# A change to a kernel

A Trainium2 kernel in raw Bass. Each change is traced through the code before it is run; then its result is given, and at the end why.

## The inputs

From the reference program:

~~~python
kernel_name = 'mk_metaformer_d1_conv_nhwc128_2ec4f1'
~~~

The reference program's inputs, by name, type and shape:

~~~text
x: float32 [4, 32, 128, 128]
L0_conv_key_w: float32 [1, 16, 16, 9, 2]
L0_conv_key_skip_w: float32 [1, 16]
L0_conv_key_skip_b: float32 [16]
L0_conv_query_w: float32 [1, 16, 16, 9, 2]
L0_conv_query_skip_w: float32 [1, 16]
L0_conv_query_skip_b: float32 [16]
L0_conv_value_w: float32 [1, 16, 16, 9, 2]
L0_conv_value_skip_w: float32 [1, 16]
L0_conv_value_skip_b: float32 [16]
L0_conv_proj_w: float32 [16, 1, 32, 17, 2]
L0_conv_proj_skip_w: float32 [16, 1]
L0_conv_proj_skip_b: float32 [1]
L0_conv_norm1_g: float32 [1]
L0_conv_norm1_b: float32 [1]
L0_conv_attn_norm_g: float32 [1]
L0_conv_attn_norm_b: float32 [1]
L0_conv_norm2_g: float32 [1]
L0_conv_norm2_b: float32 [1]
L0_conv_mixer_w1: float32 [1, 1, 32, 17, 2]
L0_conv_mixer_skip_w1: float32 [1, 1]
L0_conv_mixer_skip_b1: float32 [1]
L0_conv_mixer_norm_g1: float32 [1]
L0_conv_mixer_norm_b1: float32 [1]
L0_conv_mixer_w2: float32 [1, 1, 32, 17, 2]
L0_conv_mixer_skip_w2: float32 [1, 1]
L0_conv_mixer_skip_b2: float32 [1]
L0_conv_mixer_norm_g2: float32 [1]
L0_conv_mixer_norm_b2: float32 [1]
L0_conv_mixer_out_g: float32 [1]
L0_conv_mixer_out_b: float32 [1]
L0_ffn_W: float32 [128, 128]
L0_ffn_V: float32 [128, 128]
L0_ffn_gamma: float32 [128]
L0_ffn_beta: float32 [128]
~~~

## The kernel

This version passes the check below. Parts that the changes do not touch are left out, as marked.

~~~python
from contextlib import ExitStack
import numpy as np
import concourse.bass as bass
from concourse import mybir
F32 = mybir.dt.float32
I32 = mybir.dt.int32
ALU = mybir.AluOpType
ACT = mybir.ActivationFunctionType
AX = mybir.AxisListType
NT, H, W = 128, 128, 128
NB, TB = 4, 32
NH, HG = 16, 4
MH, MW = 32, 16
MODES = MW * 2 * MH
LH, LW = 16, 8
NF = 65
PIX = H * W
LN_C_EPS, EPS = 1e-6, 1e-5
XC = 8
XR = H // XC
LN_POOL = 9
G4 = NT // 4
# ... lines 23 to 27 left out
MIX_RING = 5
MIX_ACT = 4
LAG_LN, LAG_TR, LAG_MV, LAG_W, LAG_WX, LAG_BN = 6, 7, 8, 9, 10, 12
STEPS, BURN = 16, 8
GUESS = 0.5
Q = H // STEPS
CHUNKS = TB * Q
GR = NB
TOL = 1e-5
FUNCS = [("c", 0), ("c", 32)] + [("c", k) for k in range(1, 32)] + [("s", k) for k in range(1, 33)]
ROWS = [("c", k) for k in range(33)] + [("s", k) for k in range(1, 33)]
SCALARS = ["norm1_g", "attn_norm_g", "attn_norm_b", "norm2_g", "norm2_b", "mixer_norm_g1",
           "mixer_norm_b1", "mixer_norm_g2", "mixer_out_g", "mixer_out_b", "mixer_skip_w1",
           "mixer_skip_b1", "mixer_skip_w2"]
ROW_AT = {n: (i, 1) for i, n in enumerate(SCALARS)}
for _i, _n in enumerate(["query_skip_w", "key_skip_w", "value_skip_w", "proj_skip_w"]):
    ROW_AT[_n] = (len(SCALARS) + NH * _i, NH)
ROW_W = len(SCALARS) + 4 * NH
ROW_AT["mixer_w1"] = (ROW_W, MH * 17 * 2)
ROW_AT["mixer_w2"] = (ROW_W + MH * 17 * 2, MH * 17 * 2)
ROW_N = ROW_W + 2 * MH * 17 * 2
def constants():
    n = np.arange(128)
    def func(f, k):
        a = 2 * np.pi * n * k / 128
        return np.cos(a) if f == "c" else np.sin(a)
    half = np.array([2 ** -0.5 if f == "c" and k in (0, 32) else 1 for f, k in FUNCS])
    basis = np.stack([func(f, k) * (2 ** -0.5 if (f, k) == ("c", 0) else 1) for f, k in ROWS], 1) / 128
    gram = np.stack([func(f, k) for f, k in FUNCS[:64]], 1) / 128 * half[:64] * 16
    edge = np.zeros((128, 2, 64))
    for i, (f, k) in enumerate(FUNCS[:64]):
        edge[:, 0, i] = func(f, k) * half[i]
        edge[:, 1, i] = {"c": 1, "s": -1}[f] * func("s" if f == "c" else "c", k) * half[i]
    edge = edge.reshape(128, 128) / 128 * (8 * 2 ** 0.5)
    h = np.concatenate([np.arange(16), np.arange(-16, 0)])
# ... lines 63 to 94 left out
CONST, CONST_AT = constants()
def metaformer(nc, t, out):
# ... lines 97 to 100 left out
    with ctx:
        def sb(name, shape, dt=F32):
            return ctx.enter_context(nc.sbuf_tensor(name, shape, dt))
        def sem(name):
            return ctx.enter_context(nc.semaphore(name))
        PS = ctx.enter_context(nc.psum_tensor("PS", [128, 8, 512], F32))
        CST = sb("CST", [128, CONST.shape[1]])
        def const(name):
            a, n = CONST_AT[name]
            return CST[:, a:a + n]
# ... lines 111 to 113 left out
        def const_on(name, n):
            a = CONST_AT[name][0]
            return CST[:, a:a + n]
# ... lines 117 to 121 left out
        SML = sb("SML", [128, 2624])
        FLAG = sb("FLAG", [1, 1], I32)
        def flat(a):
            n = 1
            for k in a.shape:
                n *= k
            names = "abcde"[:len(a.shape)]
            v = a.rearrange(" ".join(names) + " -> (" + " ".join(names) + ")") if len(names) > 1 else a
            return v.unsqueeze(0)
        x_t = BIG1[:, :].rearrange("t (h w) -> t h w", w=W)
# ... lines 132 to 159 left out
        PRM = BIG3[:, 12544:12544 + ROW_N]
# ... lines 161 to 177 left out
        PROD_AT = [(BIG2, 8192), (BIG2, 9728), (BIG3, 10336), (BIG3, 2144),
                   (BIG2, 6144), (BIG2, 11264), (BIG2, 12800), (BIG2, 14336)]
        def prod(n):
            tile, a = PROD_AT[n % 8]
            return tile[:, a:a + 1536].rearrange("p (w k h) -> p w k h", k=3, h=MH)
        x_mix = BIG3[:, 5632:5632 + 512 * MIX_RING].rearrange("t (k w h) -> t k w h", k=MIX_RING, h=H)
        zt = BIG3[0:64, 0:4096].rearrange("k (t p) -> k t p", p=32)
        ta1 = BIG3[:, 4096:8192].rearrange("k (g n) -> k g n", n=H)
# ... lines 186 to 199 left out
        def wx(g):
            v = BIG3[:, :].rearrange("d (b h t) -> d b h t", b=NB, t=TB)
            return v[:, 4 * g // TB, :, 4 * g % TB:4 * g % TB + 4]
# ... lines 203 to 223 left out
        def s(name):
            if name not in scn:
                scn[name] = len(scn)
                assert len(scn) <= 54
            return sc[:, scn[name]:scn[name] + 1]
        def prm(name):
            a, n = ROW_AT[name]
            return PRM[:, a:a + n]
        def modes(a):
            return a.rearrange("t (w v h) -> t w v h", v=2, h=MH)
        z3_1 = BIG3[:, 4096:5632].rearrange("t (w k h) -> t w k h", k=3, h=MH)
        z3_2 = BIG3[:, 9216:10752].rearrange("t (w k h) -> t w k h", k=3, h=MH)
        wy_rows = nc.dram_tensor("wy_rows", [NH, 3 * MW * MH], F32).ap()
        xn_tok = nc.dram_tensor("xn_rows", [NT, H, W], F32).ap()
        xn_row = xn_tok.rearrange("t h w -> h t w")
        sems = {}
        def S(name):
            if name not in sems:
                sems[name] = sem(name)
            return sems[name]
        def bank(k):
            return PS[:, k, :]
# ... lines 246 to 252 left out
        def four(x, n):
            u, j = n // 2, n % 2
            return x[:, 8 * u:8 * u + 8, :].rearrange("h (a j t) w -> h a j (t w)", a=2, j=2)[:, :, j, :]
        def four_at(n):
            t = 8 * (n // 2) + 2 * (n % 2)
            return [t, t + 1, t + 4, t + 5]
        def columns(g):
            return x_t[:, :, 4 * g:4 * g + 4].rearrange("t h w -> t w h")
        def halves(k):
            return bank(k).rearrange("h (a x) -> h a x", a=2)
        def emptied(e, name, n):
            if (n + 1) // 2:
                e.wait_ge(S(name + "_act"), (n + 1) // 2)
            if n // 2:
                e.wait_ge(S(name + "_dve"), n // 2)
        def empty(e, name, n0, n1, move):
            act = e is scalar_engine
            for n in range(n0, n1):
                if (n % 2 == 0) == act:
                    e.wait_ge(S(name + "_filled"), n + 1)
                    move(e, n).then_inc(S(name + ("_act" if act else "_dve")), 1)
        def copy(e, o, i):
            return e.activation(o, i, ACT.Copy) if e is scalar_engine else e.tensor_copy(o, i)
        def move_rs(e, n):
            k = P1_N[n]
            return copy(e, rs[:, :, P1_T * n:P1_T * n + k],
                        PS[:, n % 4, 0:NF * k].rearrange("w (t f) -> w f t", f=NF))
        def mode_parts():
            v = PS[:, 4:6, :].rearrange("t a (k s v w) -> t s w v (a k)", k=8, s=2, v=2)
            yield slice(0, 16), v[:, 0]
            yield slice(31, 16, -1), v[:, 1, :, :, 1:16]
            yield slice(16, 17), v[:, 1, :, :, 0:1]
        def move_rx(e, n):
            return copy(e, rx[:, 4 * n:4 * n + 4, :].rearrange("f j t -> f (j t)"), bank(n % 4))
        def move_zt(base):
            return lambda e, n: copy(e, zt[:, :, 4 * n:4 * n + 4],
                                     PS[0:64, base + n % 4, :].rearrange("k (p t) -> k t p", p=4))
        def move_ta(ta, base):
            return lambda e, n: copy(e, ta[:, 4 * n:4 * n + 4, :].rearrange("k g n -> k (g n)"),
                                     bank(base + n % 4))
        def move_p2(e, n):
            k = P2_N[n]
            return copy(e, p2[:, :, P2_T * n:P2_T * n + k],
                        PS[:, 6 + n % 2, 0:33 * k].rearrange("w (t f) -> w f t", f=33))
        def move_lnw(e, n):
            return copy(e, ln_w[:, n % 2].rearrange("w (h t) -> w t h", t=4),
                        bank(n % 2).rearrange("w (t h) -> w t h", t=4))
        def at(states, g, j):
            return states[:, :, bass.ds(j, 1), TB * g:TB * g + TB]
        def start(g):
            return start_a[:, :, TB * g:TB * g + TB].unsqueeze(2)
        def sums(g, dj):
            return PS[:, g + GR * dj, 0:Q * TB].rearrange("d (q j t) -> d q j t", q=Q, t=TB)
        def unrolled(n, turn):
            for i in range(1, n):
                turn(i)
        def recur(e, sweep, starts=None, judge=None):
            def looped(n, turn):
                with e.Fori(1, n) as i:
                    turn(i)
# ... lines 313 to 328 left out
        scalar_engine = nc.scalar
        small = ctx.enter_context(nc.allow_non_contiguous_dma("weights' columns"))
        block = ctx.enter_context(nc.Block())
        @block.sync
        def _(sp):
            n = CONST_AT["edge"][0]
            sp.dma_start(CST[:, 0:n], t["const"][:, 0:n]).then_inc(S("basis_in"), 16)
            for c in range(XC):
                tokens = slice(XR * c, XR * c + XR)
                sp.dma_start(x_h[:, tokens, :], x_row[:, tokens, :]).then_inc(S(f"x_in{c}"), 16)
# ... lines 339 to 349 left out
            sp.dma_start(s("beta"), t["beta"].unsqueeze(1)).then_inc(S("w_in"), 16)
            for c in range(XC):
                sp.wait_ge(S("ln_act"), c + 1)
                sp.wait_ge(S("ln_pool"), c + 1)
# ... lines 354 to 372 left out
            sp.wait_ge(S("s_filled"), 1)
            for c in range(XC):
                sp.wait_ge(S(f"xn_out{c}"), 16)
            for c in range(XC):
                rows = slice(XR * c, XR * c + XR)
                sp.dma_start(x_t[:, rows, :], xn_tok[:, rows, :]).then_inc(S("xt_in"), 16)
            sp.wait_ge(S("ma"), 1)
            for g in range(G4):
                if g >= 3:
                    sp.wait_ge(S("xa"), g - 2)
                sp.dma_start(stage[:, g % 3, :, :],
                             x_row[:, 4 * g:4 * g + 4, :]).then_inc(S(f"stage_in{g % 3}"), 16)
            for g in range(G4):
                sp.wait_ge(S("result"), g + 1)
                sp.dma_start(out_row[:, 4 * g:4 * g + 4, :],
                             a0[:, 4 * g:4 * g + 4, :]).then_inc(S("stored"), 16)
            sp.wait_ge(S("stored"), 16 * G4)
        SMALL_IN = 10
        @block.gpsimd
        def _(pool):
            seq = [0]
            def link(ins):
                seq[0] += 1
                ins.then_inc(S("pool_seq"), 1)
                pool.wait_ge(S("pool_seq"), seq[0])
            for c in range(XC):
                if c == XC - 2:
                    pool.wait_ge(S("w_in"), 16 * SMALL_IN)
                    for k, (wt, part) in enumerate(((w_qry, 0), (w_qry, 1), (w_key, 0), (w_key, 1))):
                        last = pool.tensor_copy(qk_c[:, k, :, :], wt[:, :, 1:9, part].rearrange("n h w -> n w h"))
                    last.then_inc(S("qk_c"), 1)
                pool.wait_ge(S("ln_coef"), c + 1)
                for n in range(XR * c, XR * c + LN_POOL):
                    last = pool.tensor_scalar(x_h[:, n, :], x_h[:, n, :], ln_r[:, n:n + 1],
                                              ln_b[:, n:n + 1], ALU.mult, ALU.add)
                last.then_inc(S("ln_pool"), 1)
            pool.memset(gf, 0.0).then_inc(S("gf_zero"), 1)
            wv, ps = wcp[:, 1952:1953], wcp[:, 1953:1954]
            lows = [slice(0, 8), slice(24, 32)]
            def b(part, lo=None, w=MW):
                v = w_proj[:, :, 1:1 + w, part] if lo is None else w_proj[:, lo, 1:1 + w, part]
                return v.rearrange("n h w -> n w h")
            def a(part, k):
                return w_val[:, 8 * k:8 * k + 8, 1:9, part].rearrange("n h w -> n w h")
            for part in range(2):
                link(pool.tensor_scalar(wy[:, :, 1 + part, :], b(part), wv, None, ALU.mult))
            for k, lo in enumerate(lows):
                tk = wtmp[:, 0:LW, 8 * k:8 * k + 8]
                for part, (p, q, op) in ((0, (0, 0, ALU.add)), (0, (1, 1, ALU.subtract)),
                                      (1, (0, 1, ALU.add)), (1, (1, 0, ALU.add))):
                    o = wy[:, 0:LW, 1 + part, lo]
                    link(pool.tensor_tensor(tk, b(p, lo, LW), a(q, k), ALU.mult))
                    link(pool.tensor_tensor(o, o, tk, op))
                for part in range(2):
                    o = wy[:, 0:LW, 1 + part, lo]
                    link(pool.tensor_scalar(tk, a(part, k), ps, None, ALU.mult))
                    pool.tensor_tensor(o, o, tk, ALU.add).then_inc(S("wy"), 1)
                    pool.wait_ge(S("wy"), 2 * k + part + 1)
            wy_re, wy_im = wy[:, :, 1, :], wy[:, :, 2, :]
            link(pool.tensor_tensor(wy[:, :, 0, :], wy_re, wy_im, ALU.add))
            pool.tensor_scalar(wy[:, :, 0, :], wy[:, :, 0, :], -1.0, None, ALU.mult).then_inc(S("wy3"), 1)
            pool.tensor_tensor(wy_im, wy_im, wy_re, ALU.subtract).then_inc(S("wy3"), 1)
            pool.wait_ge(S("prod"), NH)
            pool.wait_ge(S("xt_in"), 16 * XC)
            for g in range(32):
                if g % MIX_ACT != MIX_ACT - 1:
                    if g >= MIX_RING:
                        pool.wait_ge(S("mix_filled"), g + 1 - MIX_RING)
                    pool.tensor_copy(x_mix[:, g % MIX_RING], columns(g)).then_inc(S("x_mix_pool"), 1)
            pool.wait_ge(S("kap"), 1)
            pool.wait_ge(S("a0"), 32)
            pool.wait_ge(S("mix_filled"), 32)
            for g in range(G4):
                v = slice(4 * g, 4 * g + 4)
                pool.tensor_tensor(m1[:, v, :], a0[:, v, :], kap[:, v].unsqueeze(2).to_broadcast([128, 4, W]),
                                   ALU.mult).then_inc(S("ka0"), 1)
            pool.wait_ge(S("ka0"), 32)
            for g in range(G4):
                pool.wait_ge(S(f"stage_in{g % 3}"), 16 * (g // 3 + 1))
                v = a0[:, 4 * g:4 * g + 4, :]
                pool.tensor_tensor(v, v, stage[:, g % 3, :, :], ALU.add).then_inc(S("xa"), 1)
            pool.wait_ge(S("xa"), G4)
            pool.wait_ge(S("bet"), 1)
            for i in range(G4 + 1):
                if i >= 7 and i % 4 == 3:
                    pool.wait_ge(S("ln2_coef"), (i - 3) // 4)
                if i < G4:
                    v = slice(4 * i, 4 * i + 4)
                    pool.tensor_tensor(m1[:, v, :], m1[:, v, :], bet[:, v].unsqueeze(2).to_broadcast([128, 4, W]),
                                       ALU.mult).then_inc(S("bm1"), 1)
                if i:
                    v = slice(4 * i - 4, 4 * i)
                    pool.wait_ge(S("bm1"), i)
                    pool.tensor_tensor(a0[:, v, :], a0[:, v, :], m1[:, v, :], ALU.add).then_inc(S("xm"), 1)
            pool.wait_ge(S("g0"), 1)
            pool.wait_ge(S("ln2_act"), G4)
            pool.wait_ge(S("ln2_dve"), LN2_DVE[-1])
            for g in range(G4):
                v = slice(4 * g, 4 * g + 4)
                pool.tensor_tensor(a0[:, v, :], a0[:, v, :], g0[:, v].unsqueeze(2).to_broadcast([128, 4, W]),
                                   ALU.add).then_inc(S("x1_g0"), 1)
        @block.tensor
        def _(pe):
            def mm(o, l, rhs, start=True, stop=True, **k):
                return pe.matmul(o, l, rhs, start=start, stop=stop, **k)
            def tr(o, i):
                n = i.partition_size() if callable(i.partition_size) else i.partition_size
                return pe.matmul(o, i, ident[0:n, 0:n], is_transpose=True, start=True, stop=True)
            def gram(b, q0, q1):
                tb = slice(TB * b, TB * b + TB)
                for q in range(q0, q1):
                    for j in range(4):
                        v = x_h[:, tb, 4 * q + j]
                        last = mm(PS[TB * j:TB * j + TB, 7, tb], v, v, q == 0, q == W // 4 - 1, skip_group_check=True)
                if q1 == W // 4:
                    last.then_inc(S("gram"), 1)
            pe.wait_ge(S("basis_in"), 16)
            for c in range(XC):
                pe.wait_ge(S("ln_act"), c + 1)
                pe.wait_ge(S("ln_pool"), c + 1)
                for n in range(XR * c, XR * c + XR):
                    g, j = n // P1_T, n % P1_T
                    if j == 0 and g >= 4:
                        pe.wait_ge(S("rs"), g - 3)
                    last = mm(PS[:, g % 4, NF * j:NF * j + P1_MOVE], x_h[:, n, :], basis_on)
                    if j == P1_N[g] - 1:
                        last.then_inc(S("rs_filled"), 1)
                if c >= 2:
                    gram((c - 2) // 2, 16 * (c % 2), 16 * (c % 2) + 16)
                if c == XC - 2:
                    pe.wait_ge(S("w_in"), 16 * SMALL_IN)
                    pe.wait_ge(S("qk_c"), 1)
# ... lines 505 to 530 left out
            def low_gram(j0, j1):
                for j in range(j0, j1):
                    f = rx[0:64 if j == 0 else 128, j, :]
                    mm(PS[:, 7, 128:256], f, f, j == 0, False)
            low_gram(0, 14)
# ... lines 536 to 548 left out
                    tb = slice(TB * b, TB * b + TB)
                    last = mm(PS[tb, 5, :], xlow_t[:, part, tb], u[:, :, tb], n == 0, n == 3,
                              skip_group_check=True)
            last.then_inc(S("s_filled"), 1)
            def attend(hg):
                pe.wait_ge(S("prod"), HG * (hg + 1))
                for a in range(2):
                    for k in range(2):
                        for b in range(NB):
                            tb = slice(TB * b, TB * b + TB)
                            v = prod(4 * hg + b)[:, 8 * k:8 * k + 8]
                            rhs = v[:, :, 0::2, :] if a else v[:, :, 1:2, :].to_broadcast([128, 8, 2, MH])
                            last = mm(PS[tb, 2 + k, :], prob_t[:, hg, tb], rhs, hg == 0 and a == 0,
                                      hg == 3 and a == 1, skip_group_check=True)
                return last
            gram(3, 0, 32)
            pe.wait_ge(S("prob"), 1)
            for k in range(4):
                last = tr(PS[:, 4, 128 * k:128 * k + 128], prob[:, 4 * k:4 * k + 4, :])
            last.then_inc(S("pt_filled"), 1)
            pe.wait_ge(S("prob_t"), 1)
            pe.wait_ge(S("gx"), 1)
            for b in range(NB):
                tb = slice(TB * b, TB * b + TB)
                last = mm(PS[tb, 6, 256:288], fold, gx[:, tb])
            last.then_inc(S("gf_filled"), 1)
            attend(0).then_inc(S("prod_used"), 1)
            pe.wait_ge(S("gf"), 1)
            pe.wait_ge(S("cbd"), 1)
            tr(PS[:, 6, 0:128], cbd).then_inc(S("c_filled"), 1)
            attend(1).then_inc(S("prod_used"), 1)
            pe.wait_ge(S("cft"), 1)
            tr(PS[:, 6, 128:256], cft)
            mm(PS[:, 6, 256:384], cft, gf).then_inc(S("k1_filled"), 1)
            for k in range(2):
                last = mm(bank(k), cft, t0[:, 512 * k:512 * k + 512])
            last.then_inc(S("cx_filled"), 1)
            attend(2).then_inc(S("prod_used"), 1)
            attend(3)
            mm(PS[0:1, 6, 0:1], ones[0:1, 0:1], ones[0:1, 0:1]).then_inc(S("y_filled"), 1)
            pe.wait_ge(S("dg"), 1)
            mm(PS[:, 6, 384:512], ones, dg).then_inc(S("bc_filled"), 1)
            def transposes(i, z3, n, zb):
                if n % 4 == 0:
                    pe.wait_ge(S(f"z3_{i}"), n // 4 + 1)
                for p in range(4 * n, 4 * n + 4):
                    part, w = p // 16, p % 16
                    last = tr(PS[0:64, zb + n % 4, 128 * (p % 4):128 * (p % 4) + 128], z3[:, w, 1 - part:3 - part, :])
                last.then_inc(S(f"zt{i}_filled"), 1)
            def rows(i, ta, tb):
                for n in range(8):
                    if n >= 4:
                        emptied(pe, f"ta{i}", n - 3)
                    for g in range(4 * n, 4 * n + 4):
                        last = mm(PS[:, tb + n % 4, 128 * (g % 4):128 * (g % 4) + 128],
                                  zt[:, 4 * g:4 * g + 4, :], fr[0:64, :])
                    last.then_inc(S(f"ta{i}_filled"), 1)
            pe.wait_ge(S("acft"), 1)
            for g in range(32):
                if g >= 4:
                    pe.wait_ge(S("a0"), g - 3)
                if g % MIX_ACT == MIX_ACT - 1:
                    pe.wait_ge(S("x_mix_act"), (g + 1) // MIX_ACT)
                else:
                    pe.wait_ge(S("x_mix_pool"), g + 1 - (g + 1) // MIX_ACT)
                for w in range(4):
                    last = mm(PS[:, 4 + g % 4, 128 * w:128 * w + 128], x_mix[:, g % MIX_RING, w, :], acft)
                last.then_inc(S("mix_filled"), 1)
                if g == 3:
                    pe.wait_ge(S("kap_dg"), 1)
                    mm(PS[:, 3, 0:128], ones, dg).then_inc(S("kap_filled"), 1)
                if g >= 24:
                    n = g - 24
                    if n == 0:
                        pe.wait_ge(S("kap"), 1)
                    if n >= 4:
                        pe.wait_ge(S("zt1"), n - 3)
                    transposes(1, z3_1, n, 0)
            pe.wait_ge(S("zt1"), 8)
            rows(1, ta1, 0)
            emptied(pe, "ta1", 8)
            pe.wait_ge(S("a0"), 32)
            def pair(u, ta, banks, filled):
                for a in range(2):
                    for j in range(2):
                        rows = slice(64 * j, 64 * j + 64)
                        last = mm(PS[:, banks[j], 256 * a:256 * a + 256], ta[rows, 2 * u + a, :],
                                  block_w[rows, 256 * j:256 * j + 256])
                        if a:
                            last.then_inc(S(filled), 1)
            for turn in range(0, G4 + LAG_P2, 4):
                for u in range(turn // 2, min(turn // 2 + 2, G4 // 2)):
                    if u >= 3:
                        pe.wait_ge(S("u_sum"), 2 * u - 4)
                    pair(u, ta1, [2 * u % 6, (2 * u + 1) % 6], "b1_filled")
                for g in range(max(turn - LAG_P2, 0), min(turn - LAG_P2 + 4, G4)):
                    n, j = 4 * g // P2_T, 4 * g % P2_T
                    if j == 0 and n >= 2:
                        pe.wait_ge(S("p2"), n - 1)
                    pe.wait_ge(S("m1"), 2 * (g // 2) + 2)
                    for k in range(4):
                        a = 33 * (j + k)
                        last = mm(PS[:, 6 + n % 2, a:a + P2_MOVE], m1[:, 4 * g + k, :], basis17_on)
                    if j + 4 == P2_N[n]:
                        last.then_inc(S("p2_filled"), 1)
            pe.wait_ge(S("p2"), len(P2_N))
            pe.wait_ge(S("u_sum"), G4)
            for k, (bk, a) in X1_AT.items():
                n = 68 if 0 < k < 16 else 34
                o, fn = PS[:, bk, a:a + n], p2[:, k, :]
                cos = col_modes[:, 0:34].unsqueeze(1).to_broadcast([128, n // 34, 34])
                last = mm(o, fn, cos, True, k == 0)
                if k:
                    sin = col_modes[:, 34:102] if k < 16 else col_modes[:, 68:102]
                    last = mm(o, p2[:, 16 + k, :], sin, False, True)
                if k in (7, 14, 16):
                    last.then_inc(S("x1_filled"), 1)
                if k == 7:
                    pe.wait_ge(S("rowsq"), 1)
                    mm(PS[:, 3, 0:1], dg, ones[:, 0:1]).then_inc(S("sq_filled"), 1)
            def skip_factors(n):
                if n == 4:
                    pe.wait_ge(S("dg2"), 1)
                    mm(PS[:, 3, 128:256], ones, dg)
                    pe.wait_ge(S("z0"), 1)
                    tr(PS[0:64, 3, 256:384], z0).then_inc(S("z0t_filled"), 1)
                if n == 7:
                    pe.wait_ge(S("z0t"), 1)
                    mm(PS[:, 3, 384:512], fr[0:64, :], z0t).then_inc(S("g0_filled"), 1)
# ... lines 678 to 709 left out
            def sweep(n, k0, j0, turns):
                for dj in range(0 if j0 == 0 else 1, 2):
                    for g in range(GR):
                        if dj:
                            pe.wait_ge(S("state"), GR * k0 + g + 1)
                        else:
                            pe.wait_ge(S("start"), n * GR + (g + 1))
                        mm(sums(g, dj), v_t, at(y_s, g, j0) if dj else start(g)).then_inc(S("vy"), 1)
                def turn(i):
                    for dj in range(2):
                        for g in range(GR):
                            pe.wait_ge(S("state"), i * (2 * GR) + (GR * (k0 + dj) + g + 1 - GR))
                            mm(sums(g, dj), v_t, at(y_s, g, i * 2 + (j0 + dj - 1))).then_inc(S("vy"), 1)
                turns((STEPS - j0) // 2, turn)
            def judge(p):
                pe.wait_ge(S("gap"), 1)
                tr(PS[0:1, 0, 0:128], s("gap")).then_inc(S("gap_filled"), 1)
# ... lines 727 to 735 left out
        def _(act):
            def load_table(function):
                act.activation(sc[0:1, 59:60], ident[0:1, 0:1], function)
            roots = [0]
            def root(o, i):
                roots[0] += 1
                act.wait_ge(S("root_of"), roots[0])
                act.activation(o, i, ACT.Sqrt).then_inc(S("root"), 1)
            def spectra(c):
                for n in range(len(P1_N)):
                    if (P1_T * n + P1_N[n] - 1) // XR == c:
                        act.wait_ge(S("rs_filled"), n + 1)
                        move_rs(act, n).then_inc(S("rs"), 1)
            for c in range(XC):
                root(ln_r[:, XR * c:XR * c + XR], ln_tmp[:, c % 2, :])
                act.wait_ge(S("ln_coef"), c + 1)
# ... lines 752 to 760 left out
            act.activation(v_t, PS[:, 5, 128:256], ACT.Copy).then_inc(S("wt"), 1)
            spectra(XC - 1)
            root(s("s1"), s("rt"))
            for c in (4, 5):
# ... lines 765 to 801 left out
            act.activation(ztmp, ma, ACT.Square, accum_out=s("p_ma")).then_inc(S("p_ma"), 1)
            def mix_columns(g):
                act.activation(x_mix[:, g % MIX_RING], columns(g), ACT.Copy).then_inc(S("x_mix_act"), 1)
            act.wait_ge(S("xt_in"), 16 * XC)
            mix_columns(MIX_ACT - 1)
            root(s("al"), s("rt"))
            root(s("rm"), s("rt"))
            for g in range(32):
# ... lines 810 to 812 left out
                if g == 14:
                    root(s("r1"), s("rt"))
                act.wait_ge(S("mix_filled"), g + 1)
                act.activation(a0[:, :, 4 * g:4 * g + 4],
                               PS[:, 4 + g % 4, :].rearrange("h (w t) -> h t w", w=4), ACT.Copy).then_inc(S("a0"), 1)
                if g % MIX_ACT == MIX_ACT - 1 and g + MIX_ACT < 32:
                    mix_columns(g + MIX_ACT)
            load_table(ACT.Gelu)
            empty(act, "ta1", 0, 8, move_ta(ta1, 0))
# ... lines 822 to 841 left out
            for i in range(G4 + LAG_WX):
                if i % 4 == 1 and 0 <= i // 4 - 1 < XC:
                    c = i // 4 - 1
                    root(ln_r[:, XR * c:XR * c + XR], ln_tmp[:, c % 2, :])
# ... lines 846 to 866 left out
            def sweep(n, k0, j0, turns):
                for dj in range(2):
                    for g in range(GR):
                        if j0 and dj == 0:
                            act.activation(at(y_s, g, j0), wx_step[:, g, :, j0:j0 + 1, :], ACT.Sigmoid,
                                           scale=s("bs"), bias=s("bb_guess")).then_inc(S("state"), 1)
                        else:
                            act.wait_ge(S("vy_wx"), GR * (k0 + dj - 1) + g + 1)
                            act.activation(at(y_s, g, j0 + dj), sums(g, dj), ACT.Sigmoid,
                                           bias=s("bb")).then_inc(S("state"), 1)
                def turn(i):
                    for dj in range(2):
                        for g in range(GR):
                            act.wait_ge(S("vy_wx"), i * (2 * GR) + (GR * (k0 + dj - 1) + g + 1))
                            act.activation(at(y_s, g, i * 2 + (j0 + dj)), sums(g, dj),
                                           ACT.Sigmoid, bias=s("bb")).then_inc(S("state"), 1)
# ... lines 883 to 885 left out
        def _(dve):
            seq = [0]
            def link(ins):
                seq[0] += 1
                ins.then_inc(S("dve_seq"), 1)
                dve.wait_ge(S("dve_seq"), seq[0])
            TT, TS, STT = dve.tensor_tensor, dve.tensor_scalar, dve.scalar_tensor_tensor
            roots = [0]
            def ask_root(i, eps):
                TS(s("rt"), i, eps, None, ALU.add).then_inc(S("root_of"), 1)
            def inv_root(o, i, eps, times=None):
                ask_root(i, eps)
                take_root(o, times)
            def take_root(o, times=None):
                roots[0] += 1
                dve.wait_ge(S("root"), roots[0])
                link(dve.reciprocal(o, o))
                if times is not None:
                    link(TT(o, o, times, ALU.mult))
            def ln_rows(c, src, rows):
                for row in rows:
                    last = dve.bn_stats(ln_st[:, c % 2, row, :], src[:, XR * c + row, :])
                return last
            def ln_moments(c, src, rows, eps, keep):
                st = ln_st[:, c % 2]
                link(ln_rows(c, src, rows))
                d, m, dd, v = ln_tmp[:, 4, :], ln_tmp[:, 2 + c % 2, :], ln_tmp[:, 5, :], ln_tmp[:, 6, :]
                TT(m, st[:, :, 1], st[:, :, 4], ALU.add)
                TT(v, st[:, :, 2], st[:, :, 5], ALU.add)
                link(TT(d, st[:, :, 1], st[:, :, 4], ALU.subtract))
                TS(v, v, 1.0 / W, None, ALU.mult)
                link(STT(dd, d, 0.25, d, ALU.mult, ALU.mult))
                keep = keep[:, XR * c:XR * c + XR] if keep is not None else d
                link(TT(keep, dd, v, ALU.add))
                TS(ln_tmp[:, c % 2, :], keep, eps, None, ALU.add).then_inc(S("root_of"), 1)
            def ln_coefs(c, done):
                roots[0] += 1
                dve.wait_ge(S("root"), roots[0])
                rs, b = ln_r[:, XR * c:XR * c + XR], ln_b[:, XR * c:XR * c + XR]
                link(dve.reciprocal(rs, rs))
                STT(b, ln_tmp[:, 2 + c % 2, :], -0.5, rs, ALU.mult, ALU.mult).then_inc(S(done), 1)
                dve.wait_ge(S(done), c + 1)
            dve.wait_ge(S("x_in0"), 16)
            ln_moments(0, x_h, range(XR), LN_C_EPS, row_var)
            for c in range(XC):
                if c + 1 < XC:
                    dve.wait_ge(S(f"x_in{c + 1}"), 16)
                    ln_moments(c + 1, x_h, range(XR), LN_C_EPS, row_var)
                ln_coefs(c, "ln_coef")
            link(TT(row_var, row_var, ln_r, ALU.mult))
            TT(row_var, row_var, ln_r, ALU.mult).then_inc(S("vr"), 1)
            dve.wait_ge(S("wt"), 1)
            wq, wk = prm("query_skip_w"), prm("key_skip_w")
            TT(wqk, wq, wk, ALU.mult)
            TT(aqk[:, 0, :], aqk[:, 0, :], wq, ALU.add)
            TT(pswv, prm("proj_skip_w"), prm("value_skip_w"), ALU.mult)
            link(TT(aqk[:, 2, :], aqk[:, 2, :], wk, ALU.add))
            for part, (p, q, op) in enumerate((((0, 2), (1, 3), ALU.add), ((0, 3), (1, 2), ALU.subtract))):
                link(TT(mqk[:, part, :], aqk[:, p[0], :], aqk[:, p[1], :], ALU.mult))
                link(TT(mqt, aqk[:, q[0], :], aqk[:, q[1], :], ALU.mult))
                link(TT(mqk[:, part, :], mqk[:, part, :], mqt, op))
            link(TT(mqk[:, 0, :], mqk[:, 0, :], wqk, ALU.subtract))
            link(TS(mqk[:, :, :], mqk[:, :, :], 128.0, None, ALU.mult))
            link(TS(mqn, mqk[:, 1, :], -1.0, None, ALU.mult))
            dve.wait_ge(S("v0_filled"), 1)
            link(TS(s("v0"), PS[:, 6, 0:1], 1.0 / H, None, ALU.mult))
            dve.wait_ge(S("prm"), 16 * len(ROW_AT))
            inv_root(s("s1"), s("v0"), EPS, prm("norm1_g"))
            dve.tensor_copy(s("x0"), s("s1")).then_inc(S("s1"), 1)
            for c in (4, 5):
                dve.wait_ge(S(f"xn_out{c}"), 16)
            dve.wait_ge(S("gram"), 3)
            empty(dve, "rx", 0, 8, move_rx)
            dve.wait_ge(S("edge_t_filled"), 1)
            dve.tensor_copy(edge_t, PS[0:64, 6, 384:512]).then_inc(S("edge_t"), 1)
            dve.wait_ge(S("ts"), 2)
            for part in range(2):
                for k, lo in enumerate((slice(0, 8), slice(24, 32))):
                    last = dve.tensor_copy(xlow[:, part, :, 8 * k:8 * k + 8], ts[:, 0:LW, 2 - 2 * part, lo])
            last.then_inc(S("xlow"), 1)
            TT(ts[:, :, 1, :], ts[:, :, 0, :], ts[:, :, 2, :], ALU.add).then_inc(S("ts"), 1)
            dve.wait_ge(S("xlow_filled"), 1)
            dve.tensor_copy(xlow_t.rearrange("m v t -> m (v t)"), PS[:, 6, 0:256]).then_inc(S("m_low"), 1)
            dve.wait_ge(S("m_low"), 1)
            mb = mqk[:, 0, :].unsqueeze(2).to_broadcast([128, NH, NT])
            xb = [xlow_t[:, k, :].unsqueeze(1).to_broadcast([128, NH, NT]) for k in range(2)]
            TT(u_rr, mb, xb[0], ALU.mult).then_inc(S("u_dve"), 1)
            TT(u_ri, mb, xb[1], ALU.mult).then_inc(S("u_dve"), 1)
            mb = mqk[:, 1, :].unsqueeze(2).to_broadcast([128, NH, NT])
            TT(u_ir, mb, xb[0], ALU.mult).then_inc(S("u_dve"), 1)
            dve.wait_ge(S("g_filled"), 1)
            TS(g_s, PS[:, 7, 128:128 + NT], s("s1"), None, ALU.mult).then_inc(S("g_s"), 1)
            dve.wait_ge(S("g_t_filled"), 1)
            dve.memset(cbd, 0.0)
            for b in range(NB):
                tb = slice(TB * b, TB * b + TB)
                last = TS(g_c[tb, :], PS[tb, 6, 384 + TB * b:384 + TB * b + TB], sc[tb, scn["s1"]:scn["s1"] + 1],
                          None, ALU.mult)
            link(last)
            link(TT(stmp, wqk.unsqueeze(2).to_broadcast([128, NH, TB]),
                    g_c.unsqueeze(1).to_broadcast([128, NH, TB]), ALU.mult))
            dve.wait_ge(S("s_filled"), 1)
            link(TT(scr, stmp, PS[:, 5, :].rearrange("t (n s) -> t n s", s=TB), ALU.add))
            link(dve.tensor_reduce(smax, scr, AX.X, ALU.max))
            TT(scr, scr, smax.unsqueeze(2).to_broadcast([128, NH, TB]), ALU.subtract).then_inc(S("s_shift"), 1)
            def products(hg, b0=0, b1=NB):
                if hg >= 2:
                    dve.wait_ge(S("prod_used"), hg - 1)
                for b in range(b0, b1):
                    TT(prod(4 * hg + b), xrep[:, b], wr[:, hg], ALU.mult).then_inc(S("prod"), 1)
            dve.wait_ge(S("rep"), 16 * 32)
            products(0, 0, 1)
            dve.wait_ge(S("s_exp"), 1)
            link(dve.tensor_reduce(ssum, prob, AX.X, ALU.add))
            link(dve.reciprocal(ssum, ssum))
            TT(prob, prob, ssum.unsqueeze(2).to_broadcast([128, NH, TB]), ALU.mult).then_inc(S("prob"), 1)
            dve.wait_ge(S("prob"), 1)
            products(0, 1)
            link(TT(stmp, prob, pswv.unsqueeze(2).to_broadcast([128, NH, TB]), ALU.mult))
            link(dve.tensor_reduce(c32, stmp.rearrange("t n s -> t s n"), AX.X, ALU.add))
            for b in range(NB):
                tb = slice(TB * b, TB * b + TB)
                last = dve.tensor_copy(cbd[tb, tb], c32[tb, :])
            last.then_inc(S("cbd"), 1)
            for c in (3, 6, 7):
                dve.wait_ge(S(f"xn_out{c}"), 16)
            dve.wait_ge(S("gram"), 4)
            products(1)
            dve.wait_ge(S("c_filled"), 1)
            STT(cft, PS[:, 6, 0:NT], s("s1"), ident, ALU.mult, ALU.add).then_inc(S("cft"), 1)
            dve.wait_ge(S("k1_filled"), 1)
            link(dve.tensor_copy(cf, PS[:, 6, 128:256]))
            link(TT(k1x, PS[:, 6, 256:384], cf, ALU.mult))
            link(dve.tensor_reduce(s("q"), k1x, AX.X, ALU.add))
            link(TS(s("q"), s("q"), 1.0 / PIX, None, ALU.mult))
            products(2)
            products(3)
            dve.wait_ge(S("p_cx"), 1)
            link(STT(s("q"), s("p_cx"), -2.0, s("q"), ALU.mult, ALU.add))
            dve.wait_ge(S("y_filled"), 1)
            TT(ma, cx, y_ps, ALU.add).then_inc(S("ma"), 1)
            link(dve.tensor_copy(y_m, y_ps))
            dve.wait_ge(S("ma"), 1)
            dve.wait_ge(S("p_ma"), 1)
            link(STT(s("va"), s("p_ma"), 2.0, s("q"), ALU.mult, ALU.add))
            inv_root(s("al"), s("va"), EPS, prm("attn_norm_g"))
            TS(dg, ident, s("al"), None, ALU.mult).then_inc(S("dg"), 1)
            link(TT(s("x0"), s("al"), s("al"), ALU.mult))
            link(TT(s("x0"), s("x0"), s("va"), ALU.mult))
            dve.wait_ge(S("bc_filled"), 1)
            TT(acft, cft, PS[:, 6, 384:512], ALU.mult).then_inc(S("acft"), 1)
            inv_root(s("rm"), s("x0"), EPS, prm("norm2_g"))
            link(TT(s("kappa"), s("rm"), prm("mixer_skip_w1"), ALU.mult))
            TS(dg, ident, s("kappa"), None, ALU.mult).then_inc(S("kap_dg"), 1)
            TT(s("sm"), s("rm"), s("al"), ALU.mult)
            w1 = prm("mixer_w1").rearrange("t (h w v) -> t v w h", v=2, w=17)[:, :, 1:17, :]
            mam, zwm, ztm, ym = modes(ma), modes(zw), modes(ztmp), modes(y_m)
            TT(zwm[:, :, 0, :], mam[:, :, 0, :], w1[:, 0], ALU.mult)
            TT(zwm[:, :, 1, :], mam[:, :, 0, :], w1[:, 1], ALU.mult)
            TT(ztm[:, :, 0, :], mam[:, :, 1, :], w1[:, 1], ALU.mult)
            link(TT(ztm[:, :, 1, :], mam[:, :, 1, :], w1[:, 0], ALU.mult))
            TT(zwm[:, :, 0, :], zwm[:, :, 0, :], ztm[:, :, 0, :], ALU.subtract)
            TT(zwm[:, :, 1, :], zwm[:, :, 1, :], ztm[:, :, 1, :], ALU.add).then_inc(S("zw"), 1)
            dve.wait_ge(S("zw"), 1)
            link(TS(y_m, y_m, s("al"), None, ALU.mult))
            dve.wait_ge(S("kap_filled"), 1)
            dve.tensor_copy(kap, PS[:, 3, 0:NT]).then_inc(S("kap"), 1)
            link(TT(s("x0"), s("sm"), s("sm"), ALU.mult))
            dve.wait_ge(S("p_z1"), 1)
            link(STT(s("x0"), s("p_z1"), 2.0, s("x0"), ALU.mult, ALU.mult))
            inv_root(s("r1"), s("x0"), EPS, prm("mixer_norm_g1"))
            link(TT(s("f1"), s("r1"), s("sm"), ALU.mult))
            link(TS(ztmp, y_m, s("kappa"), None, ALU.mult))
            o = z3_1.rearrange("t w k h -> t w (k h)")[:, :, MH:3 * MH]
            STT(o, zw.rearrange("t (w k) -> t w k", w=MW), s("f1"),
                ztmp.rearrange("t (w k) -> t w k", w=MW), ALU.mult, ALU.add).then_inc(S("z3_1"), 1)
            dve.wait_ge(S("z3_1"), 1)
            TS(z3_1[:, :, 0, :], z3_1[:, :, 2, :], -1.0, None, ALU.mult).then_inc(S("z3_1"), 1)
            link(TT(s("cu"), prm("mixer_skip_w1"), prm("norm2_b"), ALU.mult))
            link(TT(s("cu"), s("cu"), prm("mixer_norm_b1"), ALU.add))
            link(TT(s("cu"), s("cu"), prm("mixer_skip_b1"), ALU.add))
            for n in range(8):
                dve.wait_ge(S("zt1_filled"), n + 1)
                move_zt(0)(dve, n).then_inc(S("zt1"), 1)
            empty(dve, "ta1", 0, 8, move_ta(ta1, 0))
            for i in range(G4 + 3):
                if i < G4:
                    dve.wait_ge(S("ka0"), 2 * (i // 2) + 2)
                    dve.wait_ge(S("b1_filled"), i + 1)
                    v = four(m1, i)
                    TT(v, halves(i % 6), v, ALU.add).then_inc(S("u_sum"), 1)
                if 0 <= i - 3 < G4:
                    dve.wait_ge(S("m1"), i - 2)
                    for n in four_at(i - 3):
                        last = dve.bn_stats(st2[:, n, :], m1[:, n, :])
            link(last)
            TT(kap, st2[:, :, 1], st2[:, :, 1], ALU.mult)
            TT(bet, st2[:, :, 4], st2[:, :, 4], ALU.mult)
            link(TT(dg, st2[:, :, 2], st2[:, :, 5], ALU.add))
            link(TT(kap, kap, bet, ALU.add))
            STT(dg, kap, float(W // 2), dg, ALU.mult, ALU.add).then_inc(S("rowsq"), 1)
            for bk, k0, n in ((0, 1, 7), (1, 8, 7), (2, 15, 1)):
                dve.wait_ge(S("x1_filled"), bk + 1)
                v = PS[:, bk, 0:68 * n].rearrange("t (k s w) -> t s k w", s=2, w=34)
                dve.tensor_copy(x1m[:, k0:k0 + n].rearrange("t h v w -> t h (v w)"), v[:, 0])
                dve.tensor_copy(x1m[:, 32 - k0:32 - k0 - n:-1].rearrange("t h v w -> t h (v w)"), v[:, 1])
            dve.tensor_copy(x1m[:, 0].rearrange("t v w -> t (v w)"), PS[:, 2, 68:102])
            link(dve.tensor_copy(x1m[:, 16].rearrange("t v w -> t (v w)"), PS[:, 2, 102:136]))
            w2 = prm("mixer_w2").rearrange("t (h w v) -> t v h w", v=2, w=17)
            TT(z2[:, :, 0, :], x1m[:, :, 0, :], w2[:, 0], ALU.mult)
            TT(z2[:, :, 1, :], x1m[:, :, 0, :], w2[:, 1], ALU.mult)
            TT(z2t[:, :, 0, :], x1m[:, :, 1, :], w2[:, 1], ALU.mult)
            link(TT(z2t[:, :, 1, :], x1m[:, :, 1, :], w2[:, 0], ALU.mult))
            TT(z2[:, :, 0, :], z2[:, :, 0, :], z2t[:, :, 0, :], ALU.subtract)
            TT(z2[:, :, 1, :], z2[:, :, 1, :], z2t[:, :, 1, :], ALU.add).then_inc(S("z2"), 1)
            dve.wait_ge(S("z2"), 1)
            gg = z2g
            TT(gg[:, 0:15], z2[:, 1:16, 0, 0], z2[:, 31:16:-1, 0, 0], ALU.add)
            TT(gg[:, 15:30], z2[:, 1:16, 1, 0], z2[:, 31:16:-1, 1, 0], ALU.subtract)
            link(dve.tensor_copy(gg[:, 30:32], z2[:, 16, :, 0]))
            link(TT(gg, gg, gg, ALU.mult))
            link(dve.tensor_reduce(s("g2"), gg, AX.X, ALU.add))
            link(TS(s("g2"), s("g2"), 0.5, None, ALU.mult))
            dve.wait_ge(S("p_z2"), 1)
            link(STT(s("v2"), s("p_z2"), 2.0, s("g2"), ALU.mult, ALU.add))
            ask_root(s("v2"), EPS)
            k2, mean1 = prm("mixer_skip_w2"), s("mean1")
            link(TT(z2t.rearrange("t h v w -> t (h v w)"), z2.rearrange("t h v w -> t (h v w)"),
                    x1m.rearrange("t h v w -> t (h v w)"), ALU.mult))
            dve.tensor_reduce(s("cov"), z2t.rearrange("t h v w -> t (h v) w")[:, :, 1:17], AX.XY, ALU.add)
            link(dve.tensor_reduce(s("cov0"), z2t[:, 1:32, :, 0], AX.XY, ALU.add))
            link(STT(s("cov"), s("cov"), 2.0, s("cov0"), ALU.mult, ALU.add))
            link(STT(s("kc"), s("cov"), 2.0, k2, ALU.mult, ALU.mult))
            dve.tensor_copy(mean1, x1m[:, 0, 0, 0:1])
            link(TT(s("m1sq"), x1m[:, 0, 0, 0:1], x1m[:, 0, 0, 0:1], ALU.mult))
            dve.wait_ge(S("sq_filled"), 1)
            link(STT(s("vm1"), PS[:, 3, 0:1], 1.0 / PIX, s("m1sq"), ALU.mult, ALU.subtract))
            link(TS(s("kv"), s("vm1"), k2, k2, ALU.mult, ALU.mult))
            TT(s("cb"), prm("mixer_out_b"), prm("attn_norm_b"), ALU.add)
            take_root(s("r2"), prm("mixer_norm_g2"))
# ... lines 1126 to 1150 left out
            for i in range(G4 + LAG_BN):
                g = i - 1
                if 0 <= g < G4:
# ... lines 1154 to 1158 left out
                    if g % 4 == 3:
                        ln_moments(g // 4, a0, four_at(g % 4), EPS, None)
                    else:
                        ln_rows(g // 4, a0, four_at(g % 4))
                g = i - LAG_LN
# ... lines 1164 to 1168 left out
                if g >= 0:
                    dve.wait_ge(S("wx"), g + 1)
                    dve.bn_stats(bn_st[:, g, :], wx(g)).then_inc(S("bn"), 1)
                if i % 4 == 1 and 0 <= i // 4 - 1 < XC:
                    ln_coefs(i // 4 - 1, "ln2_coef")
            dve.memset(start_a, 0.0).then_inc(S("start"), GR)
# ... lines 1175 to 1183 left out
            def add_z(b, dj, j):
                STT(sums(b, dj), wx_step[:, b, :, bass.ds(j, 1), :], s("bs"), sums(b, dj),
                    ALU.mult, ALU.add).then_inc(S("vy_wx"), 1)
            def sweep(n, k0, j0, turns):
                for dj in range(0 if j0 == 0 else 1, 2):
                    for g in range(GR):
                        dve.wait_ge(S("vy"), GR * (k0 + dj - 1) + g + 1)
                        add_z(g, dj, j0 + dj)
                def turn(i):
                    for dj in range(2):
                        for g in range(GR):
                            dve.wait_ge(S("vy"), i * (2 * GR) + (GR * (k0 + dj - 1) + g + 1))
                            add_z(g, dj, i * 2 + (j0 + dj))
                turns((STEPS - j0) // 2, turn)
            def starts(k):
                for g in range(GR):
                    dve.wait_ge(S("state"), k * GR + (g + 1 - GR))
                    a, b = TB * g, TB * g + TB
                    last = y_s[:, :, STEPS - 1, a:b]
                    dve.tensor_copy(start_a[:, 1:Q, a:b], last[:, 0:Q - 1, :])
                    dve.tensor_copy(start_a[:, 0, a + 1:b], last[:, Q - 1, 0:TB - 1]).then_inc(S("start"), 1)
# ... lines 1205 to 1226 left out
_NAMES = ["x", "L0_conv_key_w", "L0_conv_key_skip_w", "L0_conv_query_w", "L0_conv_query_skip_w",
# ... lines 1228 to 1233 left out
def kernel(**inputs):
# ... lines 1235 to 1238 left out
    for name in _NAMES + ["const"]:
        a = np.ascontiguousarray(CONST if name == "const" else inputs[name])
        arrays[f"in_{name}"] = a
        tensors[name.replace("L0_conv_", "").replace("L0_ffn_", "")] = nc.dram_tensor(
            f"in_{name}", a.shape, mybir.dt.from_np(a.dtype), kind="ExternalInput").ap()
    out = nc.dram_tensor("out_x", inputs["x"].shape, F32, kind="ExternalOutput").ap()
# ... lines 1245 to 1248 left out
~~~

## The check

Each version is built for the chip and then run in the instruction-level simulator with its race detector on. The run must end, and the outputs must be finite and agree with the reference within bounds. A version can fail by a data race, a semaphore race, a deadlock, NaN or inf, wrong values, a read of memory that it has not written, or a refusal by the build. The simulator fills memory that was never written with NaN and refuses most reads of bytes that still belong to an earlier tile.

## Change 1, to the kernel above

~~~diff
--- before.py
+++ after.py
@@ -435,7 +435,7 @@
             pool.wait_ge(S("prod"), NH)
             pool.wait_ge(S("xt_in"), 16 * XC)
             for g in range(32):
-                if g % MIX_ACT != MIX_ACT - 1:
+                if g % 2 == 0:
                     if g >= MIX_RING:
                         pool.wait_ge(S("mix_filled"), g + 1 - MIX_RING)
                     pool.tensor_copy(x_mix[:, g % MIX_RING], columns(g)).then_inc(S("x_mix_pool"), 1)
@@ -607,10 +607,10 @@
             for g in range(32):
                 if g >= 4:
                     pe.wait_ge(S("a0"), g - 3)
-                if g % MIX_ACT == MIX_ACT - 1:
-                    pe.wait_ge(S("x_mix_act"), (g + 1) // MIX_ACT)
+                if g % 2 == 0:
+                    pe.wait_ge(S("x_mix_pool"), g // 2 + 1)
                 else:
-                    pe.wait_ge(S("x_mix_pool"), g + 1 - (g + 1) // MIX_ACT)
+                    pe.wait_ge(S("x_mix_act" if g % 4 == 3 else "x_mix_dve"), g // 4 + 1)
                 for w in range(4):
                     last = mm(PS[:, 4 + g % 4, 128 * w:128 * w + 128], x_mix[:, g % MIX_RING, w, :], acft)
                 last.then_inc(S("mix_filled"), 1)
@@ -988,6 +988,11 @@
             link(TT(scr, stmp, PS[:, 5, :].rearrange("t (n s) -> t n s", s=TB), ALU.add))
             link(dve.tensor_reduce(smax, scr, AX.X, ALU.max))
             TT(scr, scr, smax.unsqueeze(2).to_broadcast([128, NH, TB]), ALU.subtract).then_inc(S("s_shift"), 1)
+            def mix_columns(*groups):
+                for g in groups:
+                    if g >= MIX_RING:
+                        dve.wait_ge(S("mix_filled"), g + 1 - MIX_RING)
+                    dve.tensor_copy(x_mix[:, g % MIX_RING], columns(g)).then_inc(S("x_mix_dve"), 1)
             def products(hg, b0=0, b1=NB):
                 if hg >= 2:
                     dve.wait_ge(S("prod_used"), hg - 1)
@@ -1026,6 +1031,8 @@
             TT(ma, cx, y_ps, ALU.add).then_inc(S("ma"), 1)
             link(dve.tensor_copy(y_m, y_ps))
             dve.wait_ge(S("ma"), 1)
+            dve.wait_ge(S("xt_in"), 16 * XC)
+            mix_columns(1)
             dve.wait_ge(S("p_ma"), 1)
             link(STT(s("va"), s("p_ma"), 2.0, s("q"), ALU.mult, ALU.add))
             inv_root(s("al"), s("va"), EPS, prm("attn_norm_g"))
@@ -1048,9 +1055,11 @@
             TT(zwm[:, :, 1, :], zwm[:, :, 1, :], ztm[:, :, 1, :], ALU.add).then_inc(S("zw"), 1)
             dve.wait_ge(S("zw"), 1)
             link(TS(y_m, y_m, s("al"), None, ALU.mult))
+            mix_columns(5)
             dve.wait_ge(S("kap_filled"), 1)
             dve.tensor_copy(kap, PS[:, 3, 0:NT]).then_inc(S("kap"), 1)
             link(TT(s("x0"), s("sm"), s("sm"), ALU.mult))
+            mix_columns(9, 13)
             dve.wait_ge(S("p_z1"), 1)
             link(STT(s("x0"), s("p_z1"), 2.0, s("x0"), ALU.mult, ALU.mult))
             inv_root(s("r1"), s("x0"), EPS, prm("mixer_norm_g1"))
@@ -1061,6 +1070,7 @@
                 ztmp.rearrange("t (w k) -> t w k", w=MW), ALU.mult, ALU.add).then_inc(S("z3_1"), 1)
             dve.wait_ge(S("z3_1"), 1)
             TS(z3_1[:, :, 0, :], z3_1[:, :, 2, :], -1.0, None, ALU.mult).then_inc(S("z3_1"), 1)
+            mix_columns(17, 21, 25, 29)
             link(TT(s("cu"), prm("mixer_skip_w1"), prm("norm2_b"), ALU.mult))
             link(TT(s("cu"), s("cu"), prm("mixer_norm_b1"), ALU.add))
             link(TT(s("cu"), s("cu"), prm("mixer_skip_b1"), ALU.add))
~~~

### Trace

1. The diff, hunk by hunk.
 - Pool loop: the filter changes from g%4 != 3 to even g. It touches `x_mix`, `x_mix_pool` and `mix_filled`.
 - PE loop: even g waits on `x_mix_pool`, g%4==3 on `x_mix_act`, and g%4==1 on the new `x_mix_dve`.
 - Vector: a local `mix_columns` is defined, copying `columns(g)` from `x_t` into slot g%5.
 - Vector after `ma`: a wait on `xt_in` >= 128, then group 1.
 - Vector after the `y_m` scaling: group 5. After `kap` and the `x0` product: groups 9 and 13.
 - Vector after the second `z3_1` increment: groups 17, 21, 25, 29.

2. Coverage. Pool writes 0,2,...,30, which is 16 groups. Act writes 3 first, then at loop trip g%4==3 writes g+4, giving 7,...,31, which is 8 groups. Vector writes 1,5,9,13,17,21,25,29, which is 8 groups. Together these are all 32, each written once.

3. PE counts. At g=0 pool >= 1; at g=2 pool >= 2; at g=30 pool >= 16, the last of 16. At g=1 dve >= 1; at g=13, 13//4+1=4, and 13 is the fourth Vector group; at g=29 it is 8. At g=3 act >= 1; at g=31 it is 8, equal to the old (31+1)//4. Each semaphore is incremented by one engine only, on its copies, so a value names one group. Vector and Pool queues are FIFO; the Pool cores can drift apart, but an instruction's increment needs all eight cores. The counts agree.

4. Slot reuse. Does a Vector write overtake PE's read of the same slot? Group 5 takes slot 0, last read by group 0, and waits `mix_filled` >= 1, which PE's last matmul of group 0 raises. Group 17 takes slot 2, last used by 12, and waits >= 13. Group 29 takes slot 4, last used by 24, and waits >= 25. The previous writer was Pool; PE waited for that writer before its matmuls, so write after write is ordered too. On Pool, g=6 reuses slot 1 from Vector's group 1 and waits `mix_filled` >= 2, reached only after PE saw `x_mix_dve` >= 1. Act at trip 3 writes 7 into slot 2 after `mix_filled` >= 4, past group 2. Reads and writes of every slot are ordered.

5. First write of slot 1. It covers BIG3 columns 6144 to 6656. Pool used to open this slot after `prod` >= 16 and `xt_in`. Vector has no explicit `prod` wait here. It has passed `y_filled`, though, which PE signals after `attend(3)`, and that begins with `pe.wait_ge(S("prod"), HG * (hg + 1))` = 16. So all products, with their reads of older data, have completed. Vector adds the `xt_in` >= 16 * 8 = 128 wait. What of any earlier use of that space by Pool itself? Its preparation of `wy` ends in `wy3`; the products consume `wr` after `rep`, filled from rows of `wy` by sync, in lines left out. The chain from `wy3` to `rep` is therefore unseen, but `wr` cannot be right without it. Neighbours: `z3_1` ends at 5632 where `x_mix` begins, the BIG3 products occupy 2144:3680 and 10336:11872, and `PRM` starts at 12544. None meets the slot.

6. Source bytes. `x_t` is wholly loaded by eight DMAs on `xt_in`; the full total is awaited, so sharing the semaphore does no harm. Sync issues these before its `ma` wait, so no loop arises. When is `x_t` free for reuse? Pool starts writing `m1` after `mix_filled` >= 32. That implies PE passed `x_mix_dve` >= 8 at g=29, so Vector's reads are complete. `ta1` overlays 4096:8192, and its evacuation needs `ta1_filled`, which PE raises after all 32 groups. Both ends close.

7. Deadlock, early part. Vector group 1 waits for nothing of the mix loop. `dg` leads to PE's `bc_filled`, then `acft`; the `al` and `rm` roots are served by Act before its loop. Vector issues `kap_dg` and `zw` before group 5. PE does group 0 once `acft` and Pool group 0 are there, raising `mix_filled` to 1 and freeing group 5. PE reaches g=3 with groups 0 to 3 present and `kap_dg` already raised, so `kap_filled` comes. Group 9 needs `mix_filled` >= 5: PE g=4 needs `a0` >= 1 and Pool only. Group 13 needs >= 9: PE g=5 has Vector's second copy, g=7 has Act's from trip 3, and g=8 needs `a0` >= 5.

8. Can Act be blocked before that? Its lines 810 to 812 are left out. The producer of `p_z1` is not printed and presumably sits there; its visible input `zw` is signalled before group 5. The next Vector request, root `r1`, is asked after `p_z1`, and Act serves it at g == 14. To arrive at 14, Act needs `mix_filled` >= 14, so PE must finish 13, needing `x_mix_dve` >= 4: group 13 is issued before the `p_z1` wait. No cycle, since groups 9 and 13 need only Act trips up to 4.

9. Deadlock, later part. After `r1`, Vector finishes `z3_1` and starts 17 at `mix_filled` >= 13, already true. Group 21 needs >= 17: PE g=16 takes Pool data and `a0` >= 13. Group 25 needs >= 21, after PE has used 17. Group 29 needs >= 25: PE g=24 increments first and only then waits on `kap` and `z3_1`, both already signalled. Could PE at g=28 wait for `zt1` while Vector is held by 29? It waits for `zt1` >= 1 at n=4, but group 29 was released at g=24, so Vector proceeds to the `zt1` moves, whose `zt1_filled` >= 1 came at g=24. PE g=29 then finds `x_mix_dve` = 8. The chain runs out.

10. Legality and neighbours. The copy is fp32 SBUF to SBUF with matching t, w, h shapes [128, 4, 128], legal on Vector, with no overlap between source and destination for a 2-port mode to disturb. The shared port with Pool costs time only, as the Trainium skill's SBUF page says. `link` uses its own `dve_seq`, which the added copies do not increment. `ztmp`, `zw` and `y_m` are not printed with addresses; Pool could already fill every slot during their use, so an overlap there would have been unordered already. The one new semaphore is a small addition, though the total cannot be formed.

11. Weighing. No count, slot or cycle fails. The riskiest new access is the first write of slot 1, closed by `dve.wait_ge(S("y_filled"), 1)` behind PE's `prod` wait, together with the `xt_in` wait. Residual doubt lies in Act's omitted lines. The forecast is that the version passes.

Verdict before the run: it passes the check (chance of passing: 90 in 100).

### Result

The version passed the check. It also gave the right result on a Trainium2 chip.

## Why change 1 passed

A near version deadlocked:

~~~text
DeadlockException: Deadlock detected!
simulate(): machine quiescent with 52 timeline(s) still parked — deadlock:
  core 0 I-1674: parked on SemWait { wait: SyncWait { sync_type: semaphore, id: 191, ant_name: Some("x_mix_dve"), wait_mode: sem_ge_imm, wait_value: Some(4), wait_reg: None }, receive_overhead_ns: 29 }
  core 0 I-179: parked on SemWait { wait: SyncWait { sync_type: semaphore, id: 135, ant_name: Some("xa"), wait_mode: sem_ge_imm, wait_value: Some(1), wait_reg: None }, receive_overhead_ns: 0 }
[cut]
~~~

From that version to this one:

~~~diff
--- before.py
+++ after.py
@@ -1060,5 +1060,5 @@
             dve.tensor_copy(kap, PS[:, 3, 0:NT]).then_inc(S("kap"), 1)
             link(TT(s("x0"), s("sm"), s("sm"), ALU.mult))
-            mix_columns(9)
+            mix_columns(9, 13)
             dve.wait_ge(S("p_z1"), 1)
             link(STT(s("x0"), s("p_z1"), 2.0, s("x0"), ALU.mult, ALU.mult))
@@ -1071,5 +1071,5 @@
             dve.wait_ge(S("z3_1"), 1)
             TS(z3_1[:, :, 0, :], z3_1[:, :, 2, :], -1.0, None, ALU.mult).then_inc(S("z3_1"), 1)
-            mix_columns(13, 17, 21, 25, 29)
+            mix_columns(17, 21, 25, 29)
             link(TT(s("cu"), prm("mixer_skip_w1"), prm("norm2_b"), ALU.mult))
             link(TT(s("cu"), s("cu"), prm("mixer_norm_b1"), ALU.add))
~~~

The weak place is Vector's request for the `r1` root. Act runs `root(s("r1"), s("rt"))` only at g == 14, after trip 13 has passed `act.wait_ge(S("mix_filled"), g + 1)` with the value 14. PE raises `mix_filled` to 14 only after group 13, which waits for `x_mix_dve` >= 13 // 4 + 1 = 4. Group 13 is Vector's fourth copy, so it must be issued before Vector blocks in `inv_root(s("r1"), ...)`.

`mix_columns(9, 13)` does that. Group 13 needs `mix_filled` >= 9, and PE's group 8 needs Pool's fifth copy and, of Act's evacuations, only `a0` >= 5, so Act at trip 4 suffices.

In the near version the call was `mix_columns(9)`, with 13 placed after the second `z3_1` increment. PE waited for Vector's copy, Vector for Act's root, and Act for PE's group 13. The message's parked wait for `x_mix_dve` at 4 is exactly PE's wait at g = 13. The `xa` >= 1 wait is sync's, for `stage`, and is a consequence. The Vector and Act ends of the cycle are cut from the message and come from the code. The rule, a cycle of waits through in-order queues, comes from the code.

The trace in hindsight. The forecast was right. Step 8 decided it: it set "Act serves it at g == 14" against `x_mix_dve` >= 4 and saw that group 13 is issued first, which is the point the near version breaks. The recounts hold: `mix_filled` thresholds 1, 5, 9, 13, 17, 21, 25 for groups 5 to 29, and 16 + 8 + 8 = 32 groups.

Step 5 rested on the left-out path from `wy3` to `rep`, step 6 on the unprinted address of `m1`, step 8 on the unprinted producer of `p_z1`, and step 10 on the unprinted places of `ztmp`, `zw` and `y_m`. The simulator pass settles that the printed version has no cycle there and that its race detector found nothing. On the chip one right result is shown.

To carry over. When copies that feed a shared ring move onto an engine that also blocks on another engine's reply, find the ring trip at which that reply is given, and check that every copy needed to reach that trip is issued before the blocking wait.
